# A change to a kernel

A Trainium2 kernel in Tile for eight cores. Each change is traced through the code before it is run; then its result is given, and at the end why.

## The inputs

The reference program's inputs, by name, type and shape, before any split over the cores:

~~~text
x: bfloat16 [16, 192, 64, 64]
L0_conv_ln1_w: bfloat16 [192]
L0_conv_ln1_b: bfloat16 [192]
L0_conv_in_proj_w: bfloat16 [384, 192]
L0_conv_in_proj_b: bfloat16 [384]
L0_conv_dw_k: bfloat16 [192, 1, 3, 3]
L0_conv_le_k: bfloat16 [192, 1, 3, 3]
L0_conv_decay_logits: bfloat16 [4, 192]
L0_conv_mix_logits: bfloat16 [4, 192]
L0_conv_input_scale: bfloat16 [4, 192]
L0_conv_bn_w: bfloat16 [192]
L0_conv_bn_b: bfloat16 [192]
L0_conv_out_proj_w: bfloat16 [192, 192]
L0_conv_out_proj_b: bfloat16 [192]
L0_conv_ln2_w: bfloat16 [192]
L0_conv_ln2_b: bfloat16 [192]
L0_conv_fc1_w: bfloat16 [768, 192]
L0_conv_fc1_b: bfloat16 [768]
L0_conv_fc2_w: bfloat16 [192, 768]
L0_conv_fc2_b: bfloat16 [192]
L1_conv_w1: bfloat16 [48, 192]
L1_conv_gamma: bfloat16 [48]
L1_conv_beta: bfloat16 [48]
L1_conv_running_mean: bfloat16 [48]
L1_conv_running_var: bfloat16 [48]
L1_conv_w2: bfloat16 [1728, 48]
L1_conv_b2: bfloat16 [1728]
L1_conv_bias: bfloat16 [192]
~~~

## The kernel

This version passes the check below.

~~~python
import numpy as np
import concourse.bass as bass
from concourse import mybir
from concourse.libnrt import PhysicalAddress, get_fabric, logical_to_physical_core_id
BF = mybir.dt.bfloat16
F32 = mybir.dt.float32
AF = mybir.ActivationFunctionType
O = mybir.AluOpType
AX = mybir.AxisListType
C, C2, HID, NPIX = 192, 384, 768, 4096
PRE = "L0_conv_"
def input_shard_spec():
    return {}
def view(ap, off, dims):
    return bass.AP(tensor=ap.tensor, offset=ap.offset + off, ap=[list(ap.ap[0])] + [list(d) for d in dims])
def dram(t, off, dims):
    return bass.AP(tensor=t.tensor if hasattr(t, "tensor") else t, offset=off, ap=[list(d) for d in dims])
def const_table():
    t = np.zeros((128, 176), np.float32)
    t[:, 0:128] = np.eye(128)
    t[:64, 128] = 1
    t[64:, 129] = 1
    for st in range(2):
        for par in range(2):
            for half in range(2):
                t[32 * (st * 2 + par) + half, 160 + st * 2 + half] = 1
    for p in range(128):
        t[p, 164 + (p // 32) % 2] = 1
    t[:64, 166] = 1
    t[64:, 167] = 1
    t[:, 168] = 1
    t[:, 169] = -0.5
    t[:, 170] = 1e-6
    t[:, 171] = 1e-5
    t[:, 172] = -1.0 / C
    return t
PERIOD_A1 = """
    ip0:0 sm:2 r:2 GT0:0 Pt0:0 bc:1 ip1:0 bs:1 GT1:0 Pt1:0 sb:4 xna:1 ip2:0 sa:4 xnb:1 GT2:0 Pt2:0 st:3
    ip3:0 GT3:0 Pt3:0
"""
PERIOD_A2 = """
    conv1:2 bn:-2 ev1:2 ev2:2 trans:1 vert:0 sq:-1 tv:1 conv2:1 mixed:0
"""
PERIOD = """
    fa0:0 GA1:1 opA0:1 G0:0 fb0:0 x1A0:1 opA1:1 G1:0 X2A1:-1 oC0:-1 x1A1:1 t1:-2 oC1:-1 X2A0:-1 sA0:1
    opC:1 sA1:1 X2C:-1 fa1:0 t2:-2 pl:-1 hb:-1 x1C:1 sC:1 up:-1 tr0:2 G2:0 us:-1 c2:-2 bu:-1 fb1:0
    fc2A0:0 halo:-1 G3:0 stats:1 fc2A1:0 GA0:2 sm:1 fa2:0 c1:-2 rr:1 fc2A2:0 G4:0 fb2:0 gc:-1 gate:-1
    bcA0:1 G5:0 bcC:1 nA0:1 fc2A3:0 nC:1 taps:-1 fc2A4:0 wA:-1 bcA1:1 t0:-1 fc2A5:0 nA1:1 tr1:2 c0:-1
"""
TAPS = ((0, 0), (0, 1), (0, 2), (1, 0))
def mask_of(a, b):
    return get_fabric().get_dma_mask(a.rid, int(a.se_id), b.rid, int(b.se_id))
def kernel(tc, ins, outs):
    nc = tc.nc
    V, S, T, G, SY = nc.vector, nc.scalar, nc.tensor, nc.gpsimd, nc.sync
    out = outs[0][:, :, :, :].rearrange("b c h w -> b c (h w)")
    x = ins["x"][:, :, :, :].rearrange("b c h w -> b c (h w)")
    P = lambda n: ins[PRE + n]
    Q = lambda n: ins["L1_conv_" + n]
    def mm(o, l, r, start=True, stop=True):
        T.matmul(o, l, r, start=start, stop=stop, skip_group_check=True)
    pid = nc.partition_id()
    table = nc.inline_tensor(const_table())
    pools = {}
    def openp(name, kind="sb", **kw):
        c = (tc.sbuf_pool if kind == "sb" else tc.psum_pool)(name=name, bufs=1, reuse_waits="tile", **kw)
        p = c.__enter__()
        pools[name] = c
        return p
    def closep(name):
        pools.pop(name).__exit__(None, None, None)
    def tl(pool, shape, dt, name, bufs=1):
        return pool.tile(shape, dt, name=name, tag=name, bufs=bufs)
    cst = openp("cst")
    wk = openp("wk", side="right")
    pA = openp("pA", side="right")
    cf = tl(cst, [128, 176], F32, "cf")
    G.dma_start(cf[:], table[:])
    cb = tl(cst, [128, 176], BF, "cb")
    V.tensor_copy(cb[:], cf[:])
    ident, identf = cb[:, 0:128], cf[:, 0:128]
    ones_b = cb[:, 168:169]
    Pt = tl(pA, [128, 96, 2, 66], BF, "Pt")
    GT = tl(pA, [128, 8, 3, 32, 2, 8], BF, "GT")
    S1 = [tl(pA, [128, 32 * 198], BF, f"S1_{i}") for i in range(2)]
    S2a = [tl(pA, [128, 2, 16 * 132], BF, f"S2a_{i}") for i in range(2)]
    S2d = [tl(pA, [128, 2, 16 * 128], BF, f"S2d_{i}") for i in range(2)]
    SVs = {}
    G.memset(Pt[:, :, :, 0:1], 0.0)
    G.memset(Pt[:, :, :, 65:66], 0.0)
    D1 = nc.dram_tensor("D1", [64 + C * 198 + 64], BF, kind="Internal")
    D2a = nc.dram_tensor("D2a", [64 + C * 132 + 64], BF, kind="Internal")
    D2d = nc.dram_tensor("D2d", [C * 128 + 64], BF, kind="Internal")
    DV = nc.dram_tensor("DV", [96 * 512], BF, kind="Internal")
    WTA = tl(cst, [128, 2, 2, 96], BF, "WTA")
    WTB = tl(cst, [128, 2, 2, 96], BF, "WTB")
    G.memset(WTB[64:128], 0.0)
    pf = tl(cst, [96, 2, 14], F32, "pf")
    wloads = []
    def ldw(**kw):
        wloads.append(lambda: SY.dma_start(**kw))
    wo_raw = tl(wk, [96, 2, C], BF, "wo_raw")
    ldw(out=wo_raw[:], in_=P("out_proj_w")[:, :].rearrange("(b p) c -> p b c", p=96))
    f2raw = tl(wk, [96, 2, HID], BF, "f2raw")
    ldw(out=f2raw[:], in_=P("fc2_w")[:, :].rearrange("(b p) c -> p b c", p=96))
    f1raw = tl(wk, [128, 6, C], BF, "f1raw")
    ldw(out=f1raw[:], in_=P("fc1_w")[:, :].rearrange("(b p) c -> p b c", p=128))
    lw = tl(wk, [128, C], BF, "lw")
    lb = tl(wk, [128, C], BF, "lb")
    ldw(out=lw[:], in_=dram(P("ln2_w")[:], 0, [[0, 128], [1, C]]))
    ldw(out=lb[:], in_=dram(P("ln2_b")[:], 0, [[0, 128], [1, C]]))
    bi = tl(wk, [6, 128], BF, "bi")
    ldw(out=bi[:], in_=P("fc1_b")[:].rearrange("(b p) -> b p", p=128))
    w1r = tl(wk, [48, 256], BF, "w1r")
    ldw(out=w1r[:, 0:C], in_=Q("w1")[:, :])
    rows = tl(wk, [7, C], BF, "rows")
    for k, v in enumerate((P("out_proj_b"), P("fc2_b"), Q("bias"))):
        ldw(out=rows[k:k + 1], in_=v[:].unsqueeze(0))
    lrow = tl(wk, [4, 48], BF, "lrow")
    for k, n in enumerate(("gamma", "beta", "running_mean", "running_var")):
        ldw(out=lrow[k:k + 1], in_=Q(n)[:].unsqueeze(0))
    w2v = Q("w2")[:, :].rearrange("(c k) r -> c k r", k=9)
    b2v = Q("b2")[:].rearrange("(c k) -> c k", k=9)
    w2r = tl(wk, [128, 2, 4, 48], BF, "w2r")
    b2r = tl(wk, [128, 2, 4], BF, "b2r")
    ldw(out=w2r[:, 0], in_=w2v[0:128, 0:4])
    ldw(out=b2r[:, 0], in_=b2v[0:128, 0:4])
    for i in range(2):
        ldw(out=w2r[64 * i:64 * i + 64, 1], in_=w2v[128:192, 0:4])
        ldw(out=b2r[64 * i:64 * i + 64, 1], in_=b2v[128:192, 0:4])
    xs = openp("xs")
    psA = openp("psA", "ps")
    chunks = [(i, cidx) for i in range(2) for cidx in range(4)]
    xbuf = {}
    def load_x(n):
        i, cidx = chunks[n]
        xa = tl(xs, [128, 1024], BF, "xa", 7)
        xb = tl(xs, [128, 1024], BF, "xb", 7)
        sl = slice(cidx * 1024, cidx * 1024 + 1024)
        SY.dma_start(out=xa[:], in_=x[bass.ds(pid * 2 + i, 1), 0:128, sl].rearrange("o c t -> (o c) t"))
        SY.dma_start(out=xb[:], in_=x[bass.ds(pid * 2 + i, 1), 128:192, sl].to_broadcast([2, 64, 1024]))
        xbuf[n] = (xa, xb)
    load_x(0)
    wraw = tl(xs, [128, 3, C], BF, "wraw")
    SY.dma_start(out=wraw[:], in_=P("in_proj_w")[:, :].rearrange("(b p) c -> p b c", p=128))
    prm = tl(xs, [14, C], BF, "prm")
    SY.dma_start(out=prm[0:4], in_=P("decay_logits")[:, :])
    SY.dma_start(out=prm[4:8], in_=P("mix_logits")[:, :])
    SY.dma_start(out=prm[8:12], in_=P("input_scale")[:, :])
    SY.dma_start(out=prm[12:13], in_=P("bn_w")[:].unsqueeze(0))
    SY.dma_start(out=prm[13:14], in_=P("bn_b")[:].unsqueeze(0))
    kt = tl(xs, [96, 2, 2, 9], BF, "kt")
    SY.dma_start(out=kt[:, 0], in_=P("dw_k")[:, :, :, :].rearrange("(h j) o a b -> j h (o a b)", j=96))
    SY.dma_start(out=kt[:, 1], in_=P("le_k")[:, :, :, :].rearrange("(h j) o a b -> j h (o a b)", j=96))
    load_x(1)
    ln = tl(xs, [128, 2, 2], BF, "ln")
    for k, n in enumerate(("ln1_w", "ln1_b")):
        S.dma_start(out=ln[:, 0, k:k + 1], in_=P(n)[0:128].unsqueeze(1))
        S.dma_start(out=ln[0:64, 1, k:k + 1], in_=P(n)[128:192].unsqueeze(1))
    brow = tl(xs, [65, C2], BF, "brow")
    S.dma_start(out=brow[64:65], in_=P("in_proj_b")[:].unsqueeze(0))
    for n in range(2, 7):
        load_x(n)
    for f in wloads:
        f()
    def inproj_weights():
        lnf = tl(xs, [128, 2], F32, "lnf")
        V.tensor_copy(lnf[:, 0:1], ln[:, 0, 0:1])
        V.tensor_copy(lnf[0:64, 1:2], ln[0:64, 1, 0:1])
        jw = tl(xs, [128, 2], BF, "jw")
        V.tensor_scalar(jw[:, 0:1], lnf[:, 0:1], -1.0 / C, None, O.mult)
        V.tensor_scalar(jw[0:64, 1:2], lnf[0:64, 1:2], -1.0 / C, None, O.mult)
        dA = tl(xs, [128, 128], BF, "dA")
        dB = tl(xs, [64, 64], BF, "dB")
        V.tensor_scalar(dA[:], ident, lnf[:, 0:1], None, O.mult)
        V.tensor_scalar(dB[:], ident[0:64, 0:64], lnf[0:64, 1:2], None, O.mult)
        ra = tl(xs, [128, C2], BF, "ra")
        rb = tl(xs, [64, C2], BF, "rb")
        pa_ = tl(psA, [128, 2, 1024], BF, "bc")
        for b in range(3):
            T.transpose(pa_[:, 0, b * 128:b * 128 + 128], wraw[:, b, 0:128], ident)
        for b in range(3):
            T.transpose(pa_[0:64, 1, b * 128:b * 128 + 128], wraw[:, b, 128:192], ident)
        S.activation(ra[:], pa_[:, 0, 0:C2], AF.Copy, bias=0.0, scale=1.0)
        S.activation(rb[:], pa_[0:64, 1, 0:C2], AF.Copy, bias=0.0, scale=1.0)
        wst.update(dA=dA, dB=dB, jw=jw, ra=ra, rb=rb)
    wst = {}
    def WT_fold():
        dA, dB, jw, ra, rb = (wst[k] for k in ("dA", "dB", "jw", "ra", "rb"))
        oA, oB = (tl(psA, [128, 4, 256], F32, "ip", 2)[:].rearrange("p a b -> p (a b)")[:, 0:C2] for _ in range(2))
        mm(oA, dA[:], ra[:], start=True, stop=False)
        mm(oA, jw[:, 0:1].to_broadcast([128, 128]), ra[:], start=False, stop=False)
        mm(oA, jw[0:64, 1:2].to_broadcast([64, 128]), rb[:], start=False, stop=True)
        mm(oB[0:64], dB[:], rb[:], start=True, stop=False)
        mm(oB[0:64], jw[0:64, 1:2].to_broadcast([64, 64]), rb[:], start=False, stop=False)
        mm(oB[0:64], jw[:, 0:1].to_broadcast([128, 64]), ra[:], start=False, stop=True)
        mm(oB[64:65], ln[:, 0, 1:2], ra[:], start=True, stop=False)
        mm(oB[64:65], ln[0:64, 1, 1:2], rb[:], start=False, stop=True)
        wst.update(oA=oA, oB=oB)
    def WT_evac():
        oA, oB = wst["oA"], wst["oB"]
        V.tensor_copy(WTA[:], oA.rearrange("p (t h j) -> p h t j", t=2, h=2))
        S.activation(WTB[0:64], oB[0:64].rearrange("p (t h j) -> p h t j", t=2, h=2), AF.Copy, bias=0.0, scale=1.0)
        V.tensor_tensor(WTB[64:65], oB[64:65].rearrange("p (t h j) -> p h t j", t=2, h=2),
                        brow[64:65].rearrange("p (t h j) -> p h t j", t=2, h=2), O.add)
    dk = {}
    sh = [96, 2, 4]
    def decay_acts():
        pp = tl(psA, [96, 2, 16], BF, "wpA")
        for h in range(2):
            T.transpose(pp[:, h, 0:14], prm[:, 96 * h:96 * h + 96], cb[0:14, 0:14])
        V.tensor_copy(pf[:], pp[:, :, 0:14])
        th = tl(xs, sh, F32, "th")
        ti = tl(xs, sh, F32, "ti")
        ex = tl(xs, sh, F32, "ex")
        S.activation(th[:], pf[:, :, 0:4], AF.Tanh, bias=0.0, scale=0.5)
        S.activation(ti[:], pf[:, :, 8:12], AF.Tanh, bias=0.0, scale=1.0)
        mx = tl(xs, [96, 2], F32, "mx")
        V.tensor_reduce(mx[:], pf[:, :, 4:8], AX.X, O.max)
        V.tensor_tensor(ex[:], pf[:, :, 4:8], mx[:].unsqueeze(2).to_broadcast(sh), O.subtract)
        S.activation(ex[:], ex[:], AF.Exp, bias=0.0, scale=1.0)
        sm = tl(xs, [96, 2], F32, "sm")
        V.tensor_reduce(sm[:], ex[:], AX.X, O.add)
        V.reciprocal(sm[:], sm[:])
        dk.update(th=th, ti=ti, ex=ex, sm=sm)
    zb = tl(xs, [1, 64], BF, "zb")
    G.memset(zb[:], 0.0)
    def table_store(t, n, fr, rows):
        if fr:
            SY.dma_start(out=t[0:64].unsqueeze(0), in_=zb[:])
        SY.dma_start(out=t[fr + n:fr + n + 64].unsqueeze(0), in_=zb[:])
        SY.dma_start(out=t[fr:fr + n].rearrange("(h j f) -> j h f", h=2, j=96), in_=rows)
    def tap_tables():
        ktap = kt[:]
        B1 = tl(xs, [96, 2, 3, 66], BF, "B1")
        B2 = tl(xs, [96, 2, 2, 66], BF, "B2")
        G.memset(B1[:], 0.0)
        G.memset(B2[:], 0.0)
        for dh in range(3):
            V.tensor_copy(B1[:, :, dh, 0:3], view(ktap, 3 * dh + 2, [[9, 2], [-1, 3]]))
        for dh in range(2):
            V.tensor_copy(B2[:, :, dh, 0:3], view(ktap, 18 + 6 * dh + 2, [[9, 2], [-1, 3]]))
        table_store(D1, C * 198, 64, B1[:].rearrange("j h d f -> j h (d f)"))
        table_store(D2a, C * 132, 64, B2[:].rearrange("j h d f -> j h (d f)"))
    def decay_responses():
        th, ti, ex, sm = (dk[k] for k in ("th", "ti", "ex", "sm"))
        dd = tl(xs, sh, F32, "dd")
        V.tensor_scalar(dd[:], th[:], 0.5, 0.5, O.mult, O.add)
        V.tensor_scalar(dd[:], dd[:], 0.05, 0.995, O.max, O.min)
        cc_ = tl(xs, sh, F32, "cc_")
        V.tensor_scalar(cc_[:], dd[:], -1.0, 1.0, O.mult, O.add)
        V.scalar_tensor_tensor(cc_[:], ti[:], 1.0, cc_[:], O.add, O.mult)
        V.tensor_tensor(cc_[:], cc_[:], ex[:], O.mult)
        V.tensor_tensor(cc_[:], cc_[:], sm[:].unsqueeze(2).to_broadcast(sh), O.mult)
        HV = xs.tile([96, 2, 2, 128], F32, name="HV", tag="HV", bufs=1)
        zz = tl(xs, [96, 64], F32, "zz")
        G.memset(zz[:], 0.0)
        G.memset(HV[:], 0.0)
        for hv in range(2):
            for h in range(2):
                base = (hv * 2 + h) * 128
                f, b = 2 * hv, 2 * hv + 1
                V.tensor_tensor_scan(view(HV[:], base + 64, [[1, 63]]), dd[:, h, f:f + 1].to_broadcast([96, 63]),
                                     zz[:, 0:63], cc_[:, h, f:f + 1], O.mult, O.add)
                V.tensor_tensor_scan(view(HV[:], base + 62, [[-1, 63]]), dd[:, h, b:b + 1].to_broadcast([96, 63]),
                                     zz[:, 0:63], cc_[:, h, b:b + 1], O.mult, O.add)
        dk.update(HV=HV, cc_=cc_)
    def decay_tables():
        HV, cc_ = dk["HV"], dk["cc_"]
        V.tensor_tensor(HV[:, 0, :, 63], cc_[:, :, 0], cc_[:, :, 1], O.add)
        V.tensor_tensor(HV[:, 1, :, 63], cc_[:, :, 2], cc_[:, :, 3], O.add)
        ktap = kt[:]
        V.tensor_tensor(HV[:, 0, :, 62:65], HV[:, 0, :, 62:65],
                        view(ktap, 18 + 5, [[9, 2], [-1, 3]]), O.add)
        HB = tl(xs, [96, 2, 128], BF, "HB")
        V.tensor_copy(HB[:], HV[:, 0])
        HW = tl(xs, [96, 128, 2, 2], BF, "HW")
        G.memset(HW[:], 0.0)
        V.tensor_copy(HW[:, :, 1].rearrange("j t h -> j h t"), HV[:, 1])
        table_store(D2d, C * 128, 0, HB[:])
        load_S2d(0)
        for q in range(3):
            for par in range(2):
                j0 = 32 * q + 16 * par
                SY.dma_start(out=dram(DV[:], (32 * q + 4 * par) * 512, [[8 * 512, 4], [512, 4], [1, 512]]),
                             in_=HW[j0:j0 + 16].rearrange("j t e h -> j (t e h)"))
    def load_S1(q):
        k = q % 2
        SY.dma_start(out=S1[k][:], in_=dram(D1[:], 64 + 1 + 32 * q * 198, [[96 * 198, 2], [-1, 64], [1, 32 * 198]]))
    def load_S2a(q):
        for h in range(2):
            SY.dma_start(out=S2a[q % 2][:, h], in_=dram(D2a[:], 64 + 1 + (96 * h + 32 * q) * 132, [[16 * 132, 2], [-1, 64], [1, 16 * 132]]))
    def load_S2d(q):
        for h in range(2):
            SY.dma_start(out=S2d[q % 2][:, h], in_=dram(D2d[:], 63 + (96 * h + 32 * q) * 128, [[16 * 128, 2], [-1, 64], [1, 16 * 128]]))
    def load_SV(g):
        SVs[g] = tl(pA, [128, 8, 256], BF, "SV", 4)
        SY.dma_start(out=SVs[g][:], in_=dram(DV[:], g * 8 * 512, [[2, 128], [512, 8], [1, 256]]))
    xnb = [tl(xs, [128, 1024], BF, f"xnb{i}") for i in range(2)]
    for t in xnb:
        G.memset(t[64:128, :], 0.0)
        G.memset(t[64:65, :], 1.0)
    def small_var(st, n, eps, pool):
        t1 = tl(pool, [128, n], F32, "lt1", 2)
        V.tensor_scalar(t1[:], st[:, 0], 1.0 / C, None, O.mult)
        V.tensor_tensor(t1[:], t1[:], t1[:], O.mult)
        V.scalar_tensor_tensor(t1[:], st[:, 1], 1.0 / C, t1[:], O.mult, O.subtract)
        V.tensor_scalar(t1[:], t1[:], 0.0, eps, O.max, O.add)
        return t1
    def small_pow(t1, n, out_bf):
        G.tensor_tensor(out_bf, t1, cf[:, 169:170].to_broadcast([128, n]), O.pow)
    def small_r(st, n, eps, out_bf, pool):
        small_pow(small_var(st, n, eps, pool)[:], n, out_bf)
    def chunk(n):
        ops, t = {}, {}
        i, cidx = chunks[n]
        def op(f):
            ops[f.__name__] = f
            return f
        @op
        def sa():
            t["sa"] = tl(xs, [128, 1024], BF, "sa", 3)
            xa = xbuf[n][0]
            V.tensor_tensor(t["sa"][:], xa[:], xa[:], O.mult)
        @op
        def sb():
            xb = xbuf[n][1]
            V.tensor_tensor(xb[64:128], xb[64:128], xb[64:128], O.mult)
        @op
        def st():
            xa, xb = xbuf[n]
            p = t["st"] = tl(psA, [128, 2, 8], F32, "st")
            first = True
            for k, a in enumerate((xa, t["sa"])):
                for blk in range(8):
                    mm(p[:, k, blk:blk + 1], a[:, blk * 128:blk * 128 + 128], ones_b, start=first)
                    first = False
            for blk in range(8):
                mm(p[:, :, blk], xb[:, blk * 128:blk * 128 + 128], cb[:, 166:168], start=False)
        @op
        def sm():
            t["var"] = small_var(t["st"], 8, 1e-6, xs)
        @op
        def r():
            t["r"] = tl(xs, [128, 8], BF, "r", 3)
            small_pow(t["var"][:], 8, t["r"][:])
        @op
        def bc():
            p = t["bc"] = tl(psA, [128, 1024], F32, "bc")
            for blk in range(8):
                mm(p[:, blk * 128:blk * 128 + 128], t["r"][:, blk:blk + 1].to_broadcast([128, 128]), ident)
        @op
        def bs():
            t["bs"] = tl(xs, [128, 1024], BF, "bs", 2)
            S.activation(t["bs"][:], t["bc"][:], AF.Copy, bias=0.0, scale=1.0)
        @op
        def xna():
            t["xna"] = tl(xs, [128, 1024], BF, "xna", 2)
            V.tensor_tensor(t["xna"][:], xbuf[n][0][:], t["bs"][:], O.mult)
        @op
        def xnb_():
            V.tensor_tensor(xnb[n % 2][0:64, :], xbuf[n][1][0:64, :], t["bs"][0:64, :], O.mult)
        ops["xnb"] = xnb_
        def block(b4):
            h0 = cidx * 16 + b4 * 4
            def ip():
                p = t[f"ip{b4}"] = tl(psA, [128, 4, 256], F32, "bc") if (n, b4) == (7, 1) else tl(psA, [128, 4, 256], F32, "ip", 2)
                for rr in range(4):
                    tk = slice((b4 * 4 + rr) * 64, (b4 * 4 + rr) * 64 + 64)
                    for h in range(2):
                        mm(p[64 * h:64 * h + 64, rr, 0:192], t["xna"][:, tk], WTA[:, h].rearrange("p t j -> p (t j)"), start=True, stop=False)
                    for h in range(2):
                        mm(p[64 * h:64 * h + 64, rr, 0:192], xnb[n % 2][:, tk], WTB[:, h].rearrange("p t j -> p (t j)"), start=False)
            def gt():
                S.activation(GT[:, h0 // 8, :, :, i, h0 % 8:h0 % 8 + 4].rearrange("p q j r -> p (q j) r"),
                             t[f"ip{b4}"][:, :, 96:192].rearrange("p r j -> p j r"), AF.Sigmoid, bias=0.0, scale=1.0)
            def pt():
                S.activation(Pt[:, :, i, 1 + h0:5 + h0], t[f"ip{b4}"][:, :, 0:96].rearrange("p r j -> p j r"), AF.Copy, bias=0.0, scale=1.0)
            ops[f"ip{b4}"], ops[f"GT{b4}"], ops[f"Pt{b4}"] = ip, gt, pt
        for b4 in range(4):
            block(b4)
        return ops
    WO = tl(cst, [96, 2, C], BF, "WO")
    F1A = tl(cst, [128, 768], BF, "F1A")
    F1C = tl(cst, [128, 768], BF, "F1C")
    F2 = tl(cst, [128, 6, C], BF, "F2")
    f1b = tl(cst, [128, 6], F32, "f1b")
    W1 = tl(cst, [128, 2, 48], F32, "W1")
    B2f = tl(cst, [128, 2, 4], F32, "B2f")
    vec = tl(cst, [128, 2, 3], F32, "vec")
    W2 = tl(cst, [48, 2, 4, 128], BF, "W2")
    lf = tl(cst, [48, 4], F32, "lf")
    order = tc.manual_schedule(engines={mybir.EngineType.PE, mybir.EngineType.Activation, mybir.EngineType.DVE})
    order.__enter__()
    cks = [chunk(n) for n in range(8)]
    def run(*names):
        for w in names:
            k, n = w.split(":")
            cks[int(n)].pop(k)()
    run("sb:0", "sa:0")
    inproj_weights()
    run("st:0", "sm:0", "r:0")
    WT_fold()
    WT_evac()
    run("bc:0", "bs:0", "sb:1", "sa:1")
    decay_acts()
    tap_tables()
    warm0 = tl(xs, [4, 4], F32, "warm0")
    S.activation(warm0[:], cf[0:4, 0:4], AF.Sigmoid, bias=0.0, scale=1.0)
    run("xna:0", "xnb:0", "st:1", "sm:1", "r:1")
    run(*"""ip0:0 GT0:0 Pt0:0 sb:2 sa:2 ip1:0 bc:1 bs:1 GT1:0 Pt1:0 st:2 sb:3 sa:3 xna:1 xnb:1 ip2:0 GT2:0 Pt2:0 sm:2 r:2
        ip3:0 GT3:0 Pt3:0""".split())
    load_x(7)
    load_S1(0)
    load_S2a(0)
    period = [(k, int(o)) for k, o in (w.split(":") for w in PERIOD_A1.split())]
    for n in range(1, 8):
        if n == 1:
            run("st:3", "sb:4", "sa:4")
        for k, o in period[:-2] + period[:-3:-1] if n == 7 else period:
            if n + o < 8:
                cks[n + o].pop(k)()
        if n == 1:
            decay_responses()
        if n == 2:
            decay_tables()
            for g in range(4):
                load_SV(g)
        if n == 3:
            load_S1(1)
            load_S2a(1)
            load_S2d(1)
    closep("psA")
    closep("xs")
    rx = openp("rx")
    RX = tl(rx, [128, 8, 3, 512], BF, "RX")
    GS = tl(rx, [96, 8, 4], F32, "GS")
    UG = tl(rx, [48, 8, 8, 2], F32, "UG")
    HR = tl(rx, [128, 8, 192], BF, "HR")
    land = nc.dram_tensor("land", [8, 7, 128, 1536], BF, kind="Internal")
    G.memset(HR[:], 0.0)
    with tc.collective(replica_groups=[list(range(8))], shared_outs=[RX[:], GS[:], UG[:], HR[:], land[:]], sems=3 + 1 + 16 + 24) as cc:
        sem_a, sem_g, sem_u, sem_h, sem_f = cc.sems[0:3], cc.sems[3], cc.sems[4:12], cc.sems[12:20], cc.sems[20:44]
        a2 = openp("a2")
        ps2 = openp("ps2", "ps")
        tmps = [tl(a2, [128, 2, 4, 2, 66], BF, f"tmp{i}") for i in range(3)]
        for t in tmps:
            G.memset(t[:, :, :, :, 0:1], 0.0)
            G.memset(t[:, :, :, :, 65:66], 0.0)
        Rst = tl(a2, [128, 3, 16], F32, "Rst")
        c1s, c2s, tvs, trs = {}, {}, {}, {}
        def conv1(g):
            q, g4 = divmod(g, 4)
            k = q % 2
            c1 = tl(ps2, [128, 2, 4, 2, 64], F32, "c1") if g else tl(ps2, [128, 2, 4, 2, 64], F32, "c2", 2)
            for s in range(4):
                for dh in range(3):
                    for half in range(2):
                        for par in range(2):
                            jq = 16 * par + 4 * g4 + s
                            o = (jq * 3 + dh) * 66
                            hs = slice(64 * half, 64 * half + 64)
                            mm(c1[64 * par:64 * par + 64, half, s], S1[k][hs, o:o + 64],
                               Pt[hs, 32 * q + jq, :, dh:dh + 64], start=(s == 0 and dh == 0), stop=(dh == 2))
            c1s[g] = c1
        def ev1(g):
            S.activation(tmps[g % 3][:, :, :, :, 1:65].rearrange("p a s i h -> p (a s i) h"),
                         c1s.pop(g)[:].rearrange("p a s i h -> p (a s i) h"), AF.Copy, bias=0.0, scale=1.0)
        def ev2(g):
            tr_ = trs[g] = tl(a2, [128, 8, 128], BF, "tr", 2)
            G.tensor_copy(tr_[:].rearrange("p a (h i) -> p a h i", i=2), view(tmps[g % 3][:], 130, [[132, 8], [-1, 64], [-66, 2]]))
        def trans(g):
            tp = tl(ps2, [128, 8, 128], BF, "tp")
            for k in range(8):
                T.transpose(tp[:, k], trs[g][:, k], ident)
            tvs[g] = tp
        def tv(g):
            t_ = tl(a2, [128, 8, 128], BF, "tv", 2)
            V.tensor_copy(t_[:], tvs[g][:])
            tvs[g] = t_
        def vert(g):
            t_, c2, sv = tvs.pop(g), c2s[g], SVs.pop(g)
            for s in range(4):
                for par in range(2):
                    for half in range(2):
                        mm(view(c2[64 * half:64 * half + 64, par, s], 0, [[1, 64], [64, 2]]), t_[:, 4 * half + s, 64 * par:64 * par + 64],
                           view(sv[:], (par * 4 + s) * 256 + half, [[4, 64], [2, 2]]), start=False, stop=True)
        def conv2(g):
            q, g4 = divmod(g, 4)
            k = q % 2
            tm = tmps[g % 3]
            c2 = c2s[g] = tl(ps2, [128, 2, 4, 2, 64], F32, "c2", 2)
            for s in range(4):
                jl = 4 * g4 + s
                for dh in range(3):
                    for par in range(2):
                        for half in range(2):
                            pr = slice(64 * par, 64 * par + 64)
                            if dh == 1:
                                w = S2d[k][pr, half, jl * 128:jl * 128 + 64]
                            else:
                                o = jl * 132 + (66 if dh == 2 else 0)
                                w = S2a[k][pr, half, o:o + 64]
                            mm(c2[64 * half:64 * half + 64, par, s], w, tm[pr, half, s, :, dh:dh + 64],
                               start=(s == 0 and dh == 0), stop=False)
        def mixed(g):
            q, g4 = divmod(g, 4)
            c2 = c2s.pop(g)
            for par in range(2):
                j0 = 16 * par + 4 * g4
                gv = GT[:, :, q, j0:j0 + 4].rearrange("p k s i e -> p (s i) k e")
                V.tensor_tensor(gv, c2[:, par].rearrange("p s i (k e) -> p (s i) k e", k=8), gv, O.mult)
            gv = GT[:, :, q].rearrange("p k (a j) i e -> p a k (j i e)", a=2)[:, :, :, 64 * g4:64 * g4 + 64]
            return gv
        def square(gv):
            sq = tl(a2, [128, 2, 8, 64], BF, "sq", 3)
            S.activation(sq[:], gv, AF.Square, bias=0.0, scale=1.0)
            return gv, sq
        def bnstat(g, gv, sq):
            q, g4 = divmod(g, 4)
            sp = tl(ps2, [128, 512], F32, "sp")
            for t in range(4):
                stt, par = divmod(t, 2)
                mm(sp[32 * t:32 * t + 32, :], cb[:, 128:160], gv[:, par] if stt == 0 else sq[:, par])
            V.tensor_reduce(Rst[:, q, 4 * g4:4 * g4 + 4], sp[:].rearrange("p (k s e) -> p s k e", k=8, s=4), AX.XY, O.add)
        sqd = {}
        def group(g):
            def sq():
                sqd[g] = square(sqd[g])
            def mx():
                sqd[g] = mixed(g)
            def bn():
                bnstat(g, *sqd.pop(g))
            return dict(conv1=lambda: conv1(g), ev1=lambda: ev1(g), ev2=lambda: ev2(g), trans=lambda: trans(g), tv=lambda: tv(g),
                        conv2=lambda: conv2(g), vert=lambda: vert(g), mixed=mx, sq=sq, bn=bn)
        wf = tl(rx, [128, 6, 256], BF, "wf")
        fs = tl(rx, [128, 6], F32, "fs")
        ft = tl(rx, [128, 3, C], F32, "ft")
        def folds():
            for k in range(2):
                sl = slice(3 * k, 3 * k + 3)
                V.tensor_tensor(ft[:], f1raw[:, sl], lb[:].unsqueeze(1).to_broadcast([128, 3, C]), O.mult)
                yield
                V.tensor_reduce(f1b[:, sl], ft[:], AX.X, O.add)
                yield
                V.tensor_tensor(ft[:], f1raw[:, sl], lw[:].unsqueeze(1).to_broadcast([128, 3, C]), O.mult)
                yield
                V.tensor_reduce(fs[:, sl], ft[:], AX.X, O.add)
                V.tensor_scalar(fs[:, sl], fs[:, sl], 1.0 / C, None, O.mult)
                yield
                V.tensor_tensor(wf[:, sl, 0:C], ft[:], fs[:, sl].unsqueeze(2).to_broadcast([128, 3, C]), O.subtract)
                G.tensor_copy(wf[:, sl, 192:256], wf[:, sl, 128:192])
                yield
        fold = folds()
        groups = [group(g) for g in range(12)]
        period = [(k, int(o)) for k, o in (w.split(":") for w in PERIOD_A2.split())]
        lead = "conv1:0 ev1:0 ev2:0 conv1:1 ev1:1 ev2:1 conv2:0 trans:0 tv:0 conv1:2 ev1:2 ev2:2 trans:1"
        tail = "bn:9 vert:11 sq:10 mixed:11 bn:10 sq:11 bn:11"
        seq = [(k, int(g)) for k, g in (w.split(":") for w in lead.split())]
        seq += [(k, n + o) for n in range(11) for k, o in period
                if 0 <= n + o < 12 and (k, n + o) not in seq]
        seq += [(k, int(g)) for k, g in (w.split(":") for w in tail.split())]
        R2 = tl(a2, [128, 3, 2, 16], F32, "R2")
        def R2_rows(q, cols):
            for par in range(2):
                V.tensor_scalar(R2[:, q, par, cols], Rst[:, q, cols], cf[:, 164 + par:165 + par], 1.0 / 65536, O.mult, O.mult)
        for k, g in seq:
            if (k, g) == ("bn", 11):
                R2_rows(slice(0, 2), slice(0, 16))
                R2_rows(2, slice(0, 12))
            groups[g][k]()
            if k == "vert" and g + 4 < 12:
                load_SV(g + 4)
            if k == "mixed":
                next(fold, None)
            if k == "conv1" and g == 3:
                load_S1(2)
            if k == "conv2" and g == 3:
                load_S2a(2)
                load_S2d(2)
            if k == "mixed" and g % 4 == 3:
                q = g // 4
                cc.remote_dma_broadcast_einops(RX[:, :, q], GT[:, :, q].rearrange("p k j i e -> p k (j i e)"),
                                               remote_sem=sem_a[q], rearrange="R p S f -> S p R f")
        R2_rows(2, slice(12, 16))
        bp = tl(ps2, [96, 4], F32, "sp")
        mm(bp[:], R2[:].rearrange("p q a j -> p (q a j)"), cf[:, 160:164])
        bs = tl(rx, [96, 4], F32, "bs")
        V.tensor_copy(bs[:], bp[:])
        cc.remote_dma_broadcast_einops(GS[:], bs[:], remote_sem=sem_g, repeat="R p f -> S p R f")
        warm = tl(rx, [4, 4], F32, "warm")
        S.activation(warm[:], cf[0:4, 0:4], AF.Gelu, bias=0.0, scale=1.0)
        bna = tl(rx, [96, 2], F32, "bna")
        bnb = tl(rx, [96, 2], F32, "bnb")
        closep("ps2")
        closep("a2")
        closep("pA")
        def bn_coefficients():
            cc.wait_inc(sem_g, 16, acquire=[GS[:]])
            me = tl(rx, [96, 4], F32, "me")
            V.tensor_reduce(me[:], GS[:].rearrange("p r j -> p j r"), AX.X, O.add)
            va = tl(rx, [96, 2], F32, "va")
            V.tensor_tensor(va[:], me[:, 0:2], me[:, 0:2], O.mult)
            V.tensor_tensor(va[:], me[:, 2:4], va[:], O.subtract)
            V.tensor_scalar(va[:], va[:], 0.0, 1e-5, O.max, O.add)
            G.tensor_tensor(va[:], va[:], cf[0:96, 169:170].to_broadcast([96, 2]), O.pow)
            mw = tl(rx, [96, 2], F32, "mw")
            V.tensor_tensor(mw[:], me[:, 0:2], pf[:, :, 12], O.mult)
            V.tensor_tensor(bna[:], va[:], pf[:, :, 12], O.mult)
            V.tensor_tensor(bnb[:], mw[:], va[:], O.mult)
            V.tensor_tensor(bnb[:], pf[:, :, 13], bnb[:], O.subtract)
        pb = openp("pb")
        psB = openp("psB", "ps")
        for q in range(3):
            cc.wait_inc(sem_a[q], 16, acquire=[RX[:, :, q]])
        X2A = [tl(pb, [128, 2, 9, 66], BF, f"X2A{i}") for i in range(2)]
        X2C = [tl(pb, [128, 9, 66], BF, f"X2C{i}") for i in range(2)]
        for t in X2A:
            G.memset(t[:, :, :, 0:1], 0.0)
            G.memset(t[:, :, :, 65:66], 0.0)
        for t in X2C:
            G.memset(t[:, :, 0:1], 0.0)
            G.memset(t[:, :, 65:66], 0.0)
        def w_f1(dst, o):
            t_ = tl(psB, [128, 768], BF, "hp", 2)
            for b in range(6):
                T.transpose(t_[:, 128 * b:128 * b + 128], wf[:, b, o:o + 128], ident)
            V.tensor_copy(dst[:], t_[:])
        def w_f2(m3):
            t_ = tl(psB, [128, 3, C], BF, "hp", 2)
            for m in range(3):
                for b in range(2):
                    o = (m3 * 3 + m) * 128
                    T.transpose(t_[:, m, 96 * b:96 * b + 96], f2raw[:, b, o:o + 128], ident[0:96, 0:96])
            S.activation(F2[:, 3 * m3:3 * m3 + 3], t_[:], AF.Copy, bias=0.0, scale=1.0)
        def w_misc():
            t_ = tl(psB, [96, 2, C], BF, "hp", 2)
            for h in range(2):
                for b in range(2):
                    T.transpose(t_[:, h, 96 * b:96 * b + 96], wo_raw[:, b, 96 * h:96 * h + 96], ident[0:96, 0:96])
            S.activation(WO[:], t_[:], AF.Copy, bias=0.0, scale=1.0)
        def w_vec():
            t_ = tl(psB, [128, 16], BF, "hp", 2)
            T.transpose(t_[:, 0:3], rows[0:3, 0:128], ident[0:3, 0:3])
            for i in range(2):
                T.transpose(t_[64 * i:64 * i + 64, 8:11], rows[0:3, 128:192], ident[0:3, 0:3])
            V.tensor_copy(vec[:], t_[:].rearrange("p (a b) -> p a b", a=2)[:, :, 0:3])
        def w_small():
            G.tensor_copy(w1r[:, 192:256], w1r[:, 128:192])
            t_ = tl(psB, [128, 256], BF, "hp", 2)
            for h in range(2):
                T.transpose(t_[:, 48 * h:48 * h + 48], w1r[:, 128 * h:128 * h + 128], ident[0:48, 0:48])
            T.transpose(t_[:, 96:102], bi[:], ident[0:6, 0:6])
            T.transpose(t_[0:48, 128:132], lrow[:], ident[0:4, 0:4])
            V.tensor_copy(W1[:], t_[:, 0:96].rearrange("p (a b) -> p a b", a=2))
            V.tensor_tensor(f1b[:], f1b[:], t_[:, 96:102], O.add)
            V.tensor_copy(lf[:], t_[0:48, 128:132])
            V.tensor_copy(B2f[:], b2r[:])
        def w_lf():
            V.tensor_scalar(lf[:, 3:4], lf[:, 3:4], 1e-5, None, O.add)
            G.tensor_tensor(lf[:, 3:4], lf[:, 3:4], cf[0:48, 169:170], O.pow)
            V.tensor_tensor(lf[:, 0:1], lf[:, 0:1], lf[:, 3:4], O.mult)
            V.tensor_tensor(lf[:, 2:3], lf[:, 2:3], lf[:, 0:1], O.mult)
            V.tensor_tensor(lf[:, 1:2], lf[:, 1:2], lf[:, 2:3], O.subtract)
            V.tensor_scalar(lf[:, 0:1], lf[:, 0:1], 1.0 / NPIX, None, O.mult)
        def w_w2():
            for h in range(2):
                t_ = tl(psB, [48, 4, 128], BF, "hp", 2)
                for k in range(4):
                    T.transpose(t_[:, k], w2r[:, h, k], ident)
                V.tensor_copy(W2[:, h], t_[:])
        xbs = {}
        OTs = {}
        def xload(r):
            xA = tl(pb, [128, 2, 512], BF, f"xA{r}")
            xC = tl(pb, [128, 512], BF, f"xC{r}")
            ts_ = bass.ds(pid * 512, 512)
            SY.dma_start(out=xA[:], in_=x[2 * r:2 * r + 2, 0:128, ts_].rearrange("i c t -> c i t"))
            for i in range(2):
                SY.dma_start(out=xC[64 * i:64 * i + 64], in_=x[2 * r + i, 128:192, ts_])
            xbs[r] = (xA, xC)
        def superstep(r):
            ops, tiles = {}, {}
            XA, XC = X2A[r % 2], X2C[r % 2]
            xA, xC = xbs[r]
            def op(f):
                ops[f.__name__] = f
                return f
            def sb(name, shape, dt=BF, bufs=2):
                if name not in tiles:
                    tiles[name] = tl(pb, shape, dt, name, bufs)
                return tiles[name]
            def ps(name, shape, dt=F32, tag="fr", bufs=2):
                tiles[name] = tl(psB, shape, dt, tag, bufs)
                return tiles[name]
            get = tiles.__getitem__
            hw = lambda a: a.rearrange("p (h w) -> p h w", h=8)
            def image(i):
                def tr():
                    tp = ps(f"tp{i}", [96, 8, 128], BF)
                    for h in range(8):
                        for q in range(3):
                            T.transpose(tp[32 * q:32 * q + 32, h], view(RX[:, r, q], i * 8 + h, [[16, 32]]), ident)
                def GA():
                    tp = get(f"tp{i}")
                    ga = sb(f"GA{i}", [96, 2, 512], BF, 3)
                    for half in range(2):
                        S.activation(hw(ga[:, half]), tp[:, :, 64 * half:64 * half + 64],
                                     AF.Gelu, bias=bnb[:, half:half + 1], scale=bna[:, half:half + 1])
                def opA():
                    po = ps(f"po{i}", [128, 512])
                    for half in range(2):
                        mm(po[:], WO[:, half, 0:128], get(f"GA{i}")[:, half], start=half == 0, stop=half == 1)
                def x1A():
                    V.scalar_tensor_tensor(sb(f"x1A{i}", [128, 512], BF, 3)[:], get(f"po{i}")[:], vec[:, 0, 0:1], xA[:, i], O.add, O.add)
                def sA():
                    S.activation(sb(f"sA{i}", [128, 512])[:], get(f"x1A{i}")[:], AF.Square, bias=0.0, scale=1.0)
                def bcA():
                    bA = ps(f"bA{i}", [128, 512])
                    for b in range(4):
                        mm(bA[:, 128 * b:128 * b + 128], get(f"rr{i}")[:, b:b + 1].to_broadcast([128, 128]), ident)
                def nA():
                    V.tensor_tensor(sb(f"nA{i}", [128, 512])[:], get(f"x1A{i}")[:], get(f"bA{i}")[:], O.mult)
                def X2A_():
                    V.scalar_tensor_tensor(XA[:, i, 1:9, 1:65], hw(get("oA")[:, i]), vec[:, 0, 1:2], hw(get(f"x1A{i}")[:]), O.add, O.add,
                                           accum_out=sb("pl", [128, 5], F32)[:, i:i + 1])
                for n, f in dict(tr=tr, GA=GA, opA=opA, x1A=x1A, sA=sA, bcA=bcA, nA=nA, X2A=X2A_).items():
                    ops[f"{n}{i}"] = f
            for i in range(2):
                image(i)
            @op
            def opC():
                pc = ps("pc", [128, 512])
                for half in range(2):
                    for i in range(2):
                        mm(pc[64 * i:64 * i + 64], WO[:, half, 128:192], get(f"GA{i}")[:, half], start=half == 0, stop=half == 1)
            @op
            def x1C():
                V.scalar_tensor_tensor(sb("x1C", [128, 512], BF, 3)[:], get("pc")[:], vec[:, 1, 0:1], xC[:], O.add, O.add)
            @op
            def sC():
                V.tensor_tensor(sb("sC", [128, 512])[:], get("x1C")[:], get("x1C")[:], O.mult)
            @op
            def stats():
                st = ps("st", [128, 2, 2, 4])
                first = True
                for i in range(2):
                    for k, a in enumerate((get(f"x1A{i}"), get(f"sA{i}"))):
                        for b in range(4):
                            mm(st[:, k, i, b:b + 1], a[:, 128 * b:128 * b + 128], ones_b, start=first)
                            first = False
                for k, c in enumerate((get("x1C"), get("sC"))):
                    for b in range(4):
                        mm(st[:, k, :, b], c[:, 128 * b:128 * b + 128], cb[:, 166:168], start=False)
            @op
            def sm():
                tiles["var"] = small_var(get("st")[:].rearrange("p k i b -> p k (i b)"), 8, 1e-6, pb)
            @op
            def rr():
                for i in range(2):
                    small_pow(get("var")[:, 4 * i:4 * i + 4], 4, sb(f"rr{i}", [128, 4])[:])
            @op
            def bcC():
                bC = ps("bC", [128, 512])
                for b in range(4):
                    for i in range(2):
                        mm(bC[64 * i:64 * i + 64, 128 * b:128 * b + 128], get(f"rr{i}")[:, b:b + 1].to_broadcast([128, 64]), ident)
            @op
            def nC():
                V.tensor_tensor(sb("nC", [128, 512])[:], get("x1C")[:], get("bC")[:], O.mult)
            def pair(p):
                m0, m1 = 2 * p, 2 * p + 1
                def fa():
                    h0 = ps(f"h{m0}", [128, 2, 512], F32, "hp")
                    h1 = ps(f"h{m1}", [128, 2, 512], F32, "hp")
                    for i in range(2):
                        mm(h0[:, i], F1A[:, 128 * m0:128 * m0 + 128], get(f"nA{i}")[:], start=True, stop=False)
                    for m, h, st in ((m0, h0, False), (m1, h1, True)):
                        for i in range(2):
                            sl = slice(64 * i, 64 * i + 64)
                            mm(h[:, i], F1C[sl, 128 * m:128 * m + 128], get("nC")[sl], start=st, stop=not st)
                def fb():
                    for i in range(2):
                        mm(get(f"h{m1}")[:, i], F1A[:, 128 * m1:128 * m1 + 128], get(f"nA{i}")[:], start=False, stop=True)
                ops[f"fa{p}"], ops[f"fb{p}"] = fa, fb
            for p in range(3):
                pair(p)
            def slab(m):
                def act():
                    S.activation(sb("H", [128, 6, 2, 512])[:, m], get(f"h{m}")[:], AF.Gelu, bias=f1b[:, m:m + 1], scale=1.0)
                def fc2A():
                    oA = ps("oA", [128, 2, 512], F32, "A", 1) if m == 0 else get("oA")
                    for i in range(2):
                        mm(oA[:, i], F2[:, m, 0:128], get("H")[:, m, i], start=m == 0, stop=m == 5)
                ops[f"G{m}"], ops[f"fc2A{m}"] = act, fc2A
            for m in range(6):
                slab(m)
            def oC(h):
                o = ps("oC", [128, 512]) if h == 0 else get("oC")
                for m in range(3 * h, 3 * h + 3):
                    for i in range(2):
                        mm(o[64 * i:64 * i + 64], F2[:, m, 128:192], get("H")[:, m, i], start=m == 0, stop=m == 5)
            ops["oC0"], ops["oC1"] = lambda: oC(0), lambda: oC(1)
            def X2C_():
                V.scalar_tensor_tensor(XC[:, 1:9, 1:65], hw(get("oC")[:]), vec[:, 1, 1:2], hw(get("x1C")[:]), O.add, O.add,
                                       accum_out=sb("pl", [128, 5], F32)[:, 2:3])
            ops["X2C"] = X2C_
            @op
            def pl():
                V.tensor_scalar(get("pl")[:, 3:5], cf[:, 166:168], get("pl")[:, 2:3], None, O.mult)
            @op
            def up():
                u = ps("up", [48, 2])
                mm(u[:], W1[:, 0], get("pl")[:, 0:2], start=True, stop=False)
                mm(u[:], W1[:, 1], get("pl")[:, 3:5], start=False, stop=True)
            @op
            def us():
                V.tensor_copy(sb("us", [48, 2], F32)[:], get("up")[:])
            @op
            def bu():
                cc.remote_dma_broadcast_einops(UG[:, r], get("us")[:], remote_sem=sem_u[r], repeat="R p f -> S p R f")
            @op
            def hb():
                h = sb("hb", [128, 3, 64])
                G.tensor_copy(h[:, 0:2], XA[:, :, 8, 1:65])
                G.tensor_copy(h[:, 2], XC[:, 8, 1:65])
            @op
            def halo():
                comm(None, r, get("hb"))
            @op
            def gc():
                G.tensor_copy(XA[:, :, 0, 1:65], HR[:, r, 0:128].rearrange("p (i w) -> p i w", i=2))
                G.tensor_copy(XC[:, 0, 1:65], HR[:, r, 128:192])
            @op
            def gate():
                tf, tt = sb("tf", [48, 2], F32), sb("tt", [48, 2])
                cc.wait_inc(sem_u[r], 16, acquire=[UG[:, r]])
                V.tensor_reduce(tf[:], UG[:, r].rearrange("p k i -> p i k"), AX.X, O.add)
                V.tensor_scalar(tf[:], tf[:], lf[:, 0:1], lf[:, 1:2], O.mult, O.add)
                V.tensor_scalar(tt[:], tf[:], 0.0, None, O.max)
            @op
            def taps():
                wp = ps("wp", [128, 2, 4, 2])
                for h in range(2):
                    for k in range(4):
                        mm(wp[:, h, k], W2[:, h, k], get("tt")[:])
            @op
            def wA():
                a, c, wp = sb("wA", [128, 4, 2], F32), sb("wC", [128, 4], F32), get("wp")
                V.tensor_tensor(a[:], wp[:, 0], B2f[:, 0].unsqueeze(2).to_broadcast([128, 4, 2]), O.add)
                for i in range(2):
                    sl = slice(64 * i, 64 * i + 64)
                    V.tensor_tensor(c[sl], wp[sl, 1, :, i], B2f[sl, 1], O.add)
            def operands(o):
                if o < 2:
                    return XA[:, o], get("wA")[:, :, o], vec[:, 0, 2:3]
                return XC[:], get("wC")[:], vec[:, 1, 2:3]
            def conv(o):
                def first():
                    X, wv, b = operands(o)
                    S.activation(hw(sb(f"ac{o}", [128, 512], F32)[:]), X[:, 0:8, 0:64], AF.Identity, bias=b, scale=wv[:, 0:1])
                def rest():
                    X, wv, b = operands(o)
                    a, ot = hw(get(f"ac{o}")[:]), sb(f"OT{o}", [128, 512])
                    for k in (1, 2, 3):
                        dh, dw = TAPS[k]
                        V.scalar_tensor_tensor(a if k < 3 else hw(ot[:]), X[:, dh:dh + 8, dw:dw + 64], wv[:, k:k + 1], a, O.mult, O.add)
                    OTs.setdefault(r, {})[o] = ot
                    if o != 2:
                        comm(r, None, None, (2, 1) if o else (0,))
                if r < 7:
                    ops[f"t{o}"], ops[f"c{o}"] = first, rest
            for o in range(3):
                conv(o)
            @op
            def conv_pe():
                for o in range(3):
                    X, wv, b = operands(o)
                    dg = sb(f"dg{o}", [128, 4, 128], BF, 1)
                    for k in range(4):
                        V.tensor_scalar(dg[:, k], ident, wv[:, k:k + 1], None, O.mult)
                    cp = ps("cp", [128, 512])
                    for k, (dh, dw) in enumerate(TAPS):
                        mm(cp[:], dg[:, k], X[:, dh:dh + 8, dw:dw + 64], start=k == 0, stop=k == 3)
                    S.activation(sb(f"OT{o}", [128, 512])[:], cp[:], AF.Identity, bias=b, scale=1.0)
                OTs[r] = {j: get(f"OT{j}") for j in range(3)}
                comm(r, None, None, (0, 1, 2))
            return ops
        def store(send, o, pa):
            OT, b = OTs[send][o], 2 * send
            cc.wait_inc(sem_f[3 * send + o], sum(bin(mask_of(pa[k], pa[0])).count("1") for k in range(1, 8)),
                        acquire=[land[send, :, :, 512 * o:512 * o + 512]])
            for dst, p in [(out[b + o, 0:128], slice(0, 128))] if o < 2 else [(out[b + i, 128:192], slice(64 * i, 64 * i + 64)) for i in range(2)]:
                SY.dma_start(out=dst[:, 0:512], in_=OT[p])
                SY.dma_start(out=dst[:, 512:4096].rearrange("c (k t) -> c k t", k=7),
                             in_=land[send, :, p, 512 * o:512 * o + 512].rearrange("k c t -> c k t"))
        pending = []
        def comm(send, halo, hb, parts=()):
            pending.extend((send, o) for o in parts)
            todo = list(pending) if halo is not None or 1 in parts else []
            if todo:
                pending.clear()
            for arm in tc.SwitchCoreId([mybir.EngineType.Pool, mybir.EngineType.SP], n=128):
                r = arm.logical % 8
                base = arm.logical - r
                pa = [PhysicalAddress.from_phys(logical_to_physical_core_id(base + k)) for k in range(8)]
                if halo is not None and r < 7:
                    m = mask_of(pa[r], pa[r + 1])
                    cc.remote_dma(HR[:, halo], hb[:].rearrange("p a w -> p (a w)"), remote_sem=sem_h[halo],
                                  pid=pa[r + 1].pnc, routing_id=pa[r + 1].rid, dma_engine_mask=m)
                if r > 0:
                    for o in parts:
                        m = mask_of(pa[r], pa[0])
                        cc.remote_dma(land[send, r - 1, :, 512 * o:512 * o + 512], OTs[send][o][:], remote_sem=sem_f[3 * send + o],
                                      pid=pa[0].pnc, routing_id=pa[0].rid, dma_engine_mask=m)
                else:
                    for n, (k, o) in enumerate(todo):
                        if n == 0 and halo is not None:
                            edge = OTs[k][o][0:1, 0:2]
                            G.tensor_copy(edge, edge)
                        store(k, o, pa)
                if halo is not None and r > 0:
                    cc.wait_inc(sem_h[halo], bin(mask_of(pa[r - 1], pa[r])).count("1"), acquire=[HR[:, halo]])
        for r in range(8):
            xload(r)
        steps = [superstep(r) for r in range(8)]
        steps[0].pop("tr0")()
        steps[0].pop("tr1")()
        w_misc()
        w_f2(0)
        w_f2(1)
        bn_coefficients()
        w_vec()
        w_f1(F1A, 0)
        w_f1(F1C, 128)
        period = [(n, int(o)) for n, o in (w.split(":") for w in PERIOD.split())]
        offs = [o for _, o in period]
        for r in range(-max(offs), 8 - min(offs)):
            for n, o in period:
                if 0 <= r + o < 8 and n in steps[r + o]:
                    steps[r + o][n]()
                    if (n, r + o) == ("sm", 0):
                        w_small()
                    if (n, r + o) == ("nA1", 0):
                        w_w2()
                        w_lf()
        steps[7]["conv_pe"]()
        order.__exit__(None, None, None)
        closep("psB")
        closep("pb")
        closep("wk")
    closep("rx")
    closep("cst")
~~~

## The check

Each version is built for the chip and then run in the instruction-level simulator with its race detector on. The run must end, and the outputs must be finite and agree with the reference within bounds. A version can fail by a data race, a semaphore race, a deadlock, NaN or inf, wrong values, a read of memory that it has not written, or a refusal by the build. The simulator fills memory that was never written with NaN and refuses most reads of bytes that still belong to an earlier tile. Tile gives a tile its slot at its first write; tiles of one tag take their slots in the order in which the code first writes them, while other ready work may be reordered; a deadlock over slots is found when the kernel is built. The race detector takes semaphore waits and drains, with what follows from them, as order. Queue order serves between TensorE's matmuls and transposes, except in the row-tile case below; on another engine it does not order a compute instruction's write after an earlier compute instruction's read, whatever the distance. It also counts as data races, when nothing orders them, two engines on one PSUM bank and 32-partition quadrant, reads included; two matmuls from different row tiles of one tiling mode into one bank and quadrant; and two Pool instructions in which different Q7 cores both read or both write the same 16 partitions, the cores being counted from each operand's start partition. A wait on an engine's compute instruction covers its earlier compute instructions. Most reads of SBUF or PSUM bytes last written under another tensor's name are refused, padding included.

## Change 1, to the kernel above

~~~diff
--- before.py
+++ after.py
@@ -669,6 +669,10 @@
                 for k in range(4):
                     T.transpose(t_[:, k], w2r[:, h, k], ident)
                 V.tensor_copy(W2[:, h], t_[:])
+        def keep_clock(n):
+            t_ = tl(psB, [128, 512], F32, "hp", 2)
+            for _ in range(n):
+                mm(t_[:], ident, RX[:, 0, 0])
         xbs = {}
         OTs = {}
         def xload(r):
@@ -926,9 +930,11 @@
         steps = [superstep(r) for r in range(8)]
         steps[0].pop("tr0")()
         steps[0].pop("tr1")()
+        keep_clock(6)
         w_misc()
         w_f2(0)
         w_f2(1)
+        keep_clock(6)
         bn_coefficients()
         w_vec()
         w_f1(F1A, 0)
@@ -939,6 +945,8 @@
             for n, o in period:
                 if 0 <= r + o < 8 and n in steps[r + o]:
                     steps[r + o][n]()
+                    if (n, r + o) in (("opC", 0), ("stats", 0)):
+                        keep_clock(7)
                     if (n, r + o) == ("sm", 0):
                         w_small()
                     if (n, r + o) == ("nA1", 0):
~~~

### Trace

1. Hunks.
   - Hunk 1 defines `keep_clock(n)`: one `[128, 512]` F32 tile, tag "hp" (2 slots) of `psB`, and n matmuls `mm(t_[:], ident, RX[:, 0, 0])`.
   - Hunk 2 calls it with 6 after `tr1` of step 0 and with 6 before `bn_coefficients()`.
   - Hunk 3 calls it with 7 after `opC` and after `stats` of step 0. No semaphore, SBUF tile or DRAM changes.

2. Operands. `ident` is `cb[:, 0:128]`, BF, 128 by 128. `RX` is `[128, 8, 3, 512]`, so `RX[:, 0, 0]` is `[128, 512]` BF in SBUF. The output is 512 fp32, 2 KiB, one bank. The Trainium skill's PSUM page allows a matmul output of at most one bank, so this is exactly at the limit. `mm` defaults to start and stop both true, so each matmul overwrites and none adds to stale contents.

3. PSUM space. The largest "hp" tile remains `h0`, `[128, 2, 512]` F32, two banks. Two "hp" slots give 4 banks, two "fr" slots 2, and "A" 2: 8 in total. The new tile fits an existing slot, and the total does not move.

4. Are the bytes of `RX[:, 0, 0]` present at the first call? `cc.wait_inc(sem_a[q], 16, acquire=[RX[:, :, q]])` runs for q = 0, 1, 2 before any `psB` work. `tr0` and `tr1` of step 0 already read `RX[:, 0, q]` before the first call. The only writer of `RX` is the broadcast per q during the A2 groups, once each. The later calls read bytes that nobody rewrites, and `rx` closes after `psB`. The values are gated products and finite, so the identity product brings no NaN.

5. Slots, walked in PE order.
   - First call takes s0, `w_misc` s1, `w_f2(0)` s0, `w_f2(1)` s1, second call s0.
   - `w_vec` takes s1, `w_f1` for F1A s0, F1C s1, the opC call s0, the stats call s1, `w_small` s0, then `w_w2` s1 and s0.

   The allocator may choose differently once a slot is free. Does any of these wait for something later in the order? The second call waits for the ACT copy into F2 from `w_f2(0)`, which depends only on transposes already issued. `w_vec` waits for the copy from `w_f2(1)`. The opC call waits for the DVE copy into F1A, which precedes step 0's `x1A0` on DVE. None waits on later PE work.

6. Is an `h` tile live at the two period calls? Offsets run from -2 to 2, so r runs from -2 to 9. `opC:1` and `stats:1` give step 0 at r = -1. `fa0:0` for step 0 first runs at r = 0, and steps -1 and below are skipped. No "hp" accumulation is open, so neither a slot cycle nor a cleared `has_written` bit arises. In the middle trip r = 3 the tuples name steps 4, so no call is made; the same holds at r = 9.

7. A tile with no reader: does its slot come back? A tile's release depends on its accessors, here the 6 or 7 matmuls alone. The next user writes through TensorE, and the TensorE page states that matmuls start and complete in program order.

8. Row tiles are the exception. `keep_clock` uses K = 128. `w_misc` and `w_f2` transposes use K = 96, in the 128-row mode at row 0. `w_vec` uses K = 3, and `w_small` uses K = 48, 6 and 4, all starting at partition 0. Could `w_small` follow `keep_clock` in one bank with no other engine between? Yes, in s0. The conflict named is between different row tiles of one tiling mode; a 128-row tile and a 64- or 32-row tile at row 0 are different modes and share the starting rows. So this is not that conflict. The new tile is never read, so no other engine reads what it writes.

9. Bank conflicts with earlier readers. s0 before the first call held `ps2` bytes, and the pool reuse wait now falls on this call instead of `w_misc`. Before the opC call, the DVE copy of F1A must finish, since it is an accessor of the tile being replaced. Both are slot waits of Tile. The next "hp" tiles are written fully by their own transposes where read: `w_small` reads columns 0:102 and 128:132 of rows it wrote, so stale bytes from the clock tile are not read.

10. Weighing. Nothing found leads to a failure. The riskiest new access is the unread "hp" write followed by a small-K transpose in the same bank; TensorE's program-order completion and the differing tiling modes close it. The read of `RX` is closed by the `sem_a` acquire. The forecast is that the version passes, the residual doubt being how the builder treats a PSUM tile that is never read.

Verdict before the run: it passes the check (chance of passing: 91 in 100).

### Result

The version passed the check.

## Why change 1 passed

A near version deadlocked:

~~~text
concourse.bass_interp.DeadlockException: Deadlock detected!
Tile fr_3213 (needed by I-3214, InstMatmult from kernel.py::61) is waiting for a slot of tag 'fr' (without tag= or offset=, a tile's tag is its name) of pool 'psB' (bufs=2); all of that tag's slots are held by fr_3163, fr_3188.
If the tiles on a line above must be live at the same time, raise bufs= for their tag or give some of them another tag.
Core 0, ins I-3215, InstMatmult from kernel.py::61 deadlocked waiting for instruction I-3214, InstMatmult from kernel.py::61 to start in instruction I-3215
[cut]
~~~

From that version to this one:

~~~diff
--- before.py
+++ after.py
@@ -671,5 +671,5 @@
                 V.tensor_copy(W2[:, h], t_[:])
         def keep_clock(n):
-            t_ = tl(psB, [128, 512], F32, "fr", 2)
+            t_ = tl(psB, [128, 512], F32, "hp", 2)
             for _ in range(n):
                 mm(t_[:], ident, RX[:, 0, 0])
@@ -931,13 +931,13 @@
         steps[0].pop("tr0")()
         steps[0].pop("tr1")()
-        keep_clock(4)
+        keep_clock(6)
         w_misc()
         w_f2(0)
         w_f2(1)
+        keep_clock(6)
         bn_coefficients()
         w_vec()
         w_f1(F1A, 0)
         w_f1(F1C, 128)
-        keep_clock(6)
         period = [(n, int(o)) for n, o in (w.split(":") for w in PERIOD.split())]
         offs = [o for _, o in period]
@@ -946,4 +946,6 @@
                 if 0 <= r + o < 8 and n in steps[r + o]:
                     steps[r + o][n]()
+                    if (n, r + o) in (("opC", 0), ("stats", 0)):
+                        keep_clock(7)
                     if (n, r + o) == ("sm", 0):
                         w_small()
~~~

The easiest break is the tag of the filler tile. When the first `keep_clock` is issued, `tr0` and `tr1` of step 0 have each first-written an "fr" tile, and "fr" has two slots. Those slots return only after `GA0` and `GA1` read them on Activation.

The near version took "fr" as well. Its message says `fr_3213` waits while `fr_3163` and `fr_3188` hold all slots. The gaps of 25 fit a tile followed by 8 × 3 = 24 transposes, twice, so the holders are `tp0` and `tp1`, and the waiter, a matmul from line 61 in `mm`, is the first `keep_clock`. TensorE is in manual order, so `w_misc` sits behind that wait. On Activation the copy into `WO`, which needs `w_misc`, precedes `GA0`. The ring closes.

`t_ = tl(psB, [128, 512], F32, "hp", 2)` avoids it. With the two slots taken in turn, each "hp" tile that a filler replaces is released by a copy that follows transposes already issued: `w_f2(0)` before the second call, the F1A and F1C copies before the `opC` and `stats` calls. Step 0's `fa0` comes a trip later, at r = 0, so no `h` tile is open. The rule comes from the code, the message and Tile's slot rule. `RX[:, 0, 0]` lies inside the `sem_a[0]` acquire, and `start=True` overwrites stale sums.

The trace in hindsight. Step 5 decided it: the walk over the two "hp" slots shows each wait that it names met by a copy of earlier TensorE work, and step 6 adds that no `h` tile is open at r = -1. Recounted, step 3's 4 + 2 + 2 = 8 banks holds. The trace did not say that "fr" was full at the first call, which is the risk the near version shows. Step 9's claim that the first slot "held `ps2` bytes" holds wherever the slot lies, because the tags "c1", "c2", "tp" and "sp" of `ps2` take 2 + 4 + 1 + 1 = 8 banks. The pass settles, for this checker, the doubt about a PSUM tile that is never read and the row-tile question of step 8; the chip was not run.

To carry over. When filler matmuls are added under a manual schedule, check which tiles already hold the slots of the chosen tag at that point, and whether their last readers depend on work queued behind the filler on the same engine.
